# A change to a kernel

A Trainium2 kernel in raw Bass. Each change is traced through the code before it is run; then its result is given, and at the end why.

## The inputs

From the reference program:

~~~python
kernel_name = 'mk_perceiver_d1_seqx_r4_82c844'
~~~

The reference program's inputs, by name, type and shape:

~~~text
x: float32 [1, 256, 512]
ctx_2048: float32 [1, 4096, 512]
L0_xattn_Wq: float32 [512, 512]
L0_xattn_bq: float32 [512]
L0_xattn_Wkv: float32 [512, 1024]
L0_xattn_bkv: float32 [1024]
L0_xattn_Wp: float32 [512, 512]
L0_xattn_bp: float32 [512]
L0_attn_W_D_Q: float32 [512, 384]
L0_attn_W_U_Q: float32 [384, 2048]
L0_attn_W_Q_R: float32 [384, 1024]
L0_attn_W_D_KV: float32 [512, 128]
L0_attn_W_U_K: float32 [128, 2048]
L0_attn_W_K_R: float32 [512, 1024]
L0_attn_W_U_V: float32 [128, 2048]
L0_attn_W_O: float32 [2048, 512]
L0_ffn_w_gate: float32 [2048, 512]
L0_ffn_w_up: float32 [2048, 512]
L0_ffn_w_down: float32 [512, 2048]
~~~

## The kernel

This version passes the check below. Parts that the changes do not touch are left out, as marked.

~~~python
from contextlib import ExitStack
import math
import numpy as np
import concourse.bass as bass
from concourse import mybir
F32 = mybir.dt.float32
# ... lines 7 to 12 stand in the diff
P = 128
D = 512
N = 256
QT = N // P
M = 4096
KC = D // P
H, HD = 16, 32
G = 4
HG = H // G
TOK = 512
STEPS = M // TOK
SLOTS = 2 * HG
UNITS = H * QT
SCW = 1024
NCH = M // SCW
MAGIC = 12582912.0
# ... lines 29 to 33 left out
NH, DH, DR = 16, 128, 64
DCQ, DCV = 384, 128
QC = DCQ // P
I = 2048
IB = I // P
def build(nc, x, ctxT, wkv, bkvT, wq, bq, wp, bp, wdq, wuq, wqr, wdkv, wuk, wkr, wuv, wo,
          wg, wu, wd, ident, identb, rotate, cosT, sinT, had, out):
    with ExitStack() as es:
        sk_dram = nc.dram_tensor("key_scales", [G, P, P], F32).ap()
        ARENA = 208896 // 4
# ... lines 44 to 50 stand in the diff
            if len(shape) == 2:
                ap = ap.rearrange("p (a b) -> p a b", a=shape[0])
            elif len(shape) == 3:
                ap = ap.rearrange("p (a b c) -> p a b c", a=shape[0], b=shape[1])
            return ap
        def place(nbytes):
            off = top[0]
            top[0] += (nbytes + 31) // 32 * 32
            assert top[0] <= ARENA * 4, top[0]
            return off
        o_ctx = place(4 * KC * M)
        o_v32 = place(4 * M)
        o_skb = place(3 * 4 * M // 2)
        o_sc = place(2 * 4 * M)
        o_p = place(2 * M)
        o_pt = place(2 * M)
        o_kt = place(2 * 2 * M)
        o_vi = place(2 * 2 * M)
# ... lines 69 to 71 left out
        o_vb = place(2 * 2 * SCW)
        o_qt = place(2 * G * N)
        o_oall = place(4 * QT * D)
        EXTENTS = 2 + STEPS + 2 * (G - 1)
        def small(shape, dt=F32, name=[0]):
            name[0] += 1
            return es.enter_context(nc.sbuf_tensor(f"small{name[0]}", [P] + shape, dt))
        ctx16 = [at(o_ctx, [KC, M], F16), at(o_ctx + 2 * KC * M, [KC, M], F16)]
        stage = [at(o, [KC, TOK]) for o in (o_skb, o_skb + 8192, o_skb + 16384, o_p, o_pt)]
        wstage = [at(o_vb, [KC, P]), at(o_vb + 4 * D, [KC, P])]
# ... lines 82 to 89 stand in the diff
        k32 = at(o_k32, [2, TOK])
        kb = at(o_kb, [2, TOK], BF16)
        vb = at(o_vb, [2, SCW], BF16)
        qT = at(o_qt, [G, N], BF16)
        o_all = at(o_oall, [QT, D])
        wq_sb = at(o_sc, [KC, D])
        x_sb = at(o_sc + 8192, [QT, D])
        xn = at(o_sc + 12288, [QT, D])
        xnT = at(o_sc + 16384, [KC, N])
        q32 = at(o_sc + 20480, [QT, D])
        bq_sb = at(o_sc + 24576, [D])
        qb = at(o_sc + 26624, [QT, D], BF16)
        id32 = small([P])
        idb = small([P], BF16)
        bkv_sb = small([2 * G])
        stats = small([QT, 6])
        mv = small([QT, 2])
        rstd = small([QT])
        qmax = small([QT * H])
        sq = small([QT * H])
        nsq = small([QT * H])
        qinv = small([QT * H])
        xmax = small([EXTENTS])
        xunit = small([EXTENTS])
        xscale = small([EXTENTS])
        unscale = small([2 * 2, STEPS])
        skall = small([P])
        skT = small([P])
        kinv = small([H])
        vmax = small([STEPS])
        sv = small([G])
        vinv = small([G])
# ... lines 122 to 128 stand in the diff
        def sem(name):
            return es.enter_context(nc.semaphore(name))
        ld_ctx = [sem(f"ld_ctx{j}") for j in range(STEPS)]
        ld_wkv = [sem("ld_wk"), sem("ld_wv")]
        xst = sem("scale_steps")
        xwh, xwl = sem("weights_high"), sem("weights_low")
        xm, xr_, xs, xhi, xlo, xlu, xlp = (sem(n) for n in (
            "absmax_done", "absmax_spread", "split_scale", "high_parts", "low_parts", "scaled_by_pool",
            "low_parts_by_pool"))
        ld_x, ld_wq, ld_const, ld_bq = sem("ld_x"), sem("ld_wq"), sem("ld_const"), sem("ld_bq")
        ld_skb = [sem(f"ld_skb{b}") for b in range(3)]
        st_sk = sem("st_sk")
        chain = sem("dve_chain")
        achain = sem("act_chain")
        s_std, s_xn, s_xnT, s_xnTe, s_q, s_qb, s_qT, s_qTe = (sem(n) for n in (
            "std_done", "xn_done", "xnT_psum", "xnT_sbuf", "q_psum", "qb_done", "qT_psum", "qT_sbuf"))
        s_var = sem("var_done")
        kmax, kscale, kinvs = sem("k_max"), sem("k_scale"), sem("k_inverse")
        kproj, kevac, kx, kxu, kbr, kbt, kbe = (sem(n) for n in (
            "k_projected", "k_evacuated", "k_turned", "k_scaled", "k_rounded", "k_back", "k_stored"))
        vscale, vunit, kunit = sem("v_scales"), sem("v_units"), sem("k_units")
# ... lines 150 to 159 stand in the diff
        mla = {}
        for name, shape in (("dq", [KC, DCQ]), ("dkv", [KC, DCV]), ("kr", [KC, NH * DR]), ("qr", [QC, NH * DR]),
                            ("uk", [NH * DH]), ("uq", [QC, NH * DH]), ("uv", [NH * DH])):
            mla[name] = at(off, shape)
            off += 4 * int(np.prod(shape))
        assert off <= o_skb
        WCH = 2048
        wg32 = at(o_ctx + 8192, [KC, I])
        wu32 = at(o_ctx + 8192 + 32768, [KC, I])
# ... lines 169 to 198 left out
        assert rest + 24064 <= o_p and o_ctx + 73728 + 8192 <= o_skb
        qbT = at(o_p, [NH, N])
        v2 = at(o_p + 16384, [QT, NH * DH])
        kbT = at(o_p + 32768, [NH, N])
        qrT = at(o_p + 49152, [NH // 2, N])
        krT = at(o_p + 57344, [NH // 2, N])
        assert o_p + 65536 <= o_oall
        oT2 = qbT
        y_sb = at(o_p, [QT, I])
        ti = at(o_p + 16384, [QT, I], BF16)
        x1 = o_all
        nmax2 = small([2, QT])
        sum2 = small([2, QT])
        wsum = small([12])
        wmean = small([3])
        winv = small([3])
        amax = small([QT])
        ascale = small([QT])
        deq = small([3, QT])
        MEAN_AT = (0, 10)
        BF = 92
        ld_a = {n: sem("ld_w_" + n) for n in mla}
        ld_xr, ld_wp, ld_rope = sem("ld_xr"), sem("ld_wp"), sem("ld_rope")
        ld_wo, ld_g, ld_u = sem("ld_wo"), sem("ld_gate"), sem("ld_up")
        ld_d = [sem(f"ld_down{k}") for k in range(4)]
        oxt, oxe, wpp, oxp, x1s = (sem(n) for n in ("ox_turned", "ox_stored", "wp_scaled", "ox_projected", "x1_done"))
        pj, pja, pjd, rp, rpu = (sem(n) for n in ("job_done", "job_by_act", "job_by_dve", "rotated", "rope_done"))
        sc2, nb2, ex2, pn2, pt2, pe2, av2, as2, wo2 = (sem(n) for n in (
            "scores2", "bias2", "exp2", "p2_scaled", "p2_turned", "p2_stored", "av2", "av2_stored", "wo2_done"))
        xrb = sem("bias_in_residual")
        ones_s, wgs, wum = sem("ones_set"), sem("w_summed"), sem("w_mean")
        xis, xit, xie, gp, ga, gd = (sem(n) for n in (
            "xi_done", "xi_turned", "xi_stored", "gate_up_psum", "silu_done", "gated"))
        wdclip, wdm, wdsc, wdr, wdch, tern = (sem(n) for n in (
            "down_clipped", "down_mean_psum", "down_scale", "down_rounded", "pool_chain", "ternary_steps"))
        fwp, bfd, bfp = sem("butterflies_by_pool"), sem("butterfly_steps"), sem("butterfly_steps_by_pool")
        fw, ut, ue, hp, ye, tis, tit, tie, dn, fin, st_out = (sem(n) for n in (
# ... lines 236 to 242 left out
        def butterflies(eng, t, cols, mark, done):
            for stage in range(4):
# ... lines 245 to 247 left out
                eng.tensor_tensor(b[:, :, 0, :, cols], a[:, :, 0, :, cols], a[:, :, 1, :, cols],
                                  ALU.add).then_inc(mark, 1)
# ... lines 250 to 275 left out
        NJ = len(JOBS)
        KR0, QR0, UK0, UQ0, V0 = 2, 6, 10, 18, 26
        NROPE = NH // 2
        need_w = {0: ["dq"], 1: ["dkv"], KR0: ["kr"], QR0: ["qr"], UK0: ["uk"], UQ0: ["uq"], V0: ["uv"]}
        block = es.enter_context(nc.Block())
        SLOT_END = UNITS + 3
        V_LAG = 3
        PRE = STEPS + V_LAG
        def tasks(s):
# ... lines 285 to 293 stand in the diff
            return 2 + j
        def extent(e):
            if 2 <= e < 2 + STEPS:
                tok = slice((e - 2) * TOK, (e - 1) * TOK)
                return stage[(e - 2) % len(stage)], [part[:, :, tok] for part in ctx16]
            return wstage[e % 2], w16[e % 2]
        def weights_due(s):
            g, i = (s + SLOTS) // SLOTS, (s + SLOTS) % SLOTS
            if i == SLOTS // 2 - 2 and 1 <= g < G:
                return weights_extent(g, 1)
            if i == SLOTS - 2 and g + 1 < G:
# ... lines 305 to 307 left out
        def _(sp):
            sp.dma_start(x_sb, x.rearrange("(t p) d -> p t d", p=P)).then_inc(ld_x, 16)
            sp.dma_start(id32[:, :], ident).then_inc(ld_const, 16)
            sp.dma_start(idb[:, :], identb).then_inc(ld_const, 16)
# ... lines 312 to 324 left out
            for g in range(G):
                if g + 1 < G:
                    sp.wait_ge(kproj, STEPS * (g + 1))
                    if g:
                        sp.wait_ge(vtr, NCH * g)
# ... lines 330 to 332 left out
                sp.wait_ge(st_sk, 16 * (g + 1))
                for hh in range(HG):
                    for half in range(2):
                        n = skb_half(HG * g + hh, half)
                        if n == 0:
                            sp.wait_ge(xlo, ctx_extent(STEPS))
                            sp.wait_ge(xlp, STEPS)
                        if n >= 3:
# ... lines 341 to 347 stand in the diff
                        sp.wait_ge(vtr, NCH * (g + 1))
                        sp.dma_start(wstage[1], wkv[:, g + 1, 1]).then_inc(ld_wkv[1], 16)
            sp.wait_ge(vproj, STEPS * G)
            sp.wait_ge(vtr, NCH * G)
            sp.wait_ge(kbt, STEPS * G)
            sp.dma_start(xr, x.rearrange("(t p) d -> p t d", p=P)).then_inc(ld_xr, 16)
            sp.dma_start(wp_sb, wp).then_inc(ld_wp, 16)
            sp.dma_start(bp_sb, bp.partition_broadcast(P)).then_inc(ld_wp, 16)
            sp.wait_ge(vproj, STEPS * G)
            sp.wait_ge(vint, NCH * G)
# ... lines 358 to 365 stand in the diff
            sp.dma_start(had_sb, had).then_inc(ld_const, 16)
            sp.wait_ge(pj, UQ0)
            sp.dma_start(wg32, wg).then_inc(ld_g, 16)
            sp.wait_ge(pj, NJ)
            sp.wait_ge(rpu, NROPE)
            sp.dma_start(wo_sb, wo).then_inc(ld_wo, 16)
            sp.dma_start(wu32, wu).then_inc(ld_u, 16)
            for k in range(4):
# ... lines 374 to 385 left out
        def p_bank(u, q):
            return 5 if u >= UNITS - SLOTS and q % 2 else 4
        @block.tensor
        def _(pe):
# ... lines 390 to 407 left out
            def turn_queries():
                pe.wait_ge(s_qb, 1)
                pe.wait_ge(xs, ctx_extent(STEPS))
                for t in range(QT):
                    for g in range(G):
                        last = pe.transpose(ps[:, 2, :].bitcast(BF16)[:, (t * G + g) * P:(t * G + g + 1) * P],
                                            qb[:, t, g * P:(g + 1) * P], idb[:, :])
                last.then_inc(s_qT, 1)
            def project(g, t, ks):
# ... lines 417 to 426 left out
                tok = slice(j * TOK, (j + 1) * TOK)
# ... lines 428 to 462 left out
            def turn_back(g, j):
# ... lines 464 to 468 left out
                for b in range(4):
                    last = pe.transpose(ps[:, 6, :].bitcast(BF16)[:, b * P:(b + 1) * P],
                                        kb[:, n % 2, b * P:(b + 1) * P], idb[:, :])
# ... lines 472 to 479 left out
            def scores(u, c):
                h, t = u // QT, u % QT
                g, r = h // HG, 32 * (h % HG)
                n = u * NCH + c
                if u == 0 and c == 0:
                    pe.wait_ge(s_qTe, 1)
                if n >= 2:
                    pe.wait_ge(scu, n - 1)
                elif n == 1:
                    free(3)
                if c == 0:
# ... lines 491 to 509 stand in the diff
                h = u // QT
                g, r = h // HG, 32 * (h % HG)
                free(6)
                pe.wait_ge(tdve, u + 1)
# ... lines 514 to 520 stand in the diff
            def turn_values(g, c):
                free(6)
                pe.wait_ge(vint, NCH * g + c + 1)
                for b in range(8):
                    last = pe.transpose(ps[:, 6, :].bitcast(BF16)[:, b * P:(b + 1) * P],
                                        vb[:, c % 2, b * P:(b + 1) * P], idb[:, :])
                last.then_inc(vtr, 1)
                read[6] = (vst, NCH * g + c + 1)
            spread_max(0)
# ... lines 530 to 547 left out
            for s in range(SLOT_END):
                todo = tasks(s)
                now = 0 <= s < UNITS
                late = 0 <= s - 2 < UNITS
                g, t0 = todo[0] if todo else (0, None)
                first = s // SLOTS if now and s % SLOTS < 2 else None
# ... lines 554 to 558 left out
                if 0 <= s - 3 < UNITS:
# ... lines 560 to 574 left out
                if first is not None:
                    turn_values(first, 2 * (s % SLOTS))
# ... lines 577 to 585 left out
                if first is not None:
                    turn_values(first, 2 * (s % SLOTS) + 1)
# ... lines 588 to 595 left out
            for t in range(QT):
                pe.wait_ge(pvu, UNITS)
# ... lines 598 to 639 left out
            def scores2(h):
# ... lines 641 to 645 left out
                for t in range(QT):
                    o = ps[:, h % 2, t * N:(t + 1) * N]
                    q = slice(t * P, (t + 1) * P)
# ... lines 649 to 693 left out
            for t in range(QT):
                pe.wait_ge(xis, t + 1)
                for k in range(KC):
                    last = pe.transpose(ps[:, 4 + t, :].bitcast(BF16)[:, k * P:(k + 1) * P],
                                        xi[:, t, k * P:(k + 1) * P], idb[:, :])
# ... lines 699 to 729 left out
            def turn_ti(t):
                for half in range(2):
                    pe.wait_ge(tis, 2 * t + half + 1)
                    if t:
                        pe.wait_ge(tie, half + 1)
                    for b in range(8):
                        last = pe.transpose(ps[:, half, :].bitcast(BF16)[:, b * P:(b + 1) * P],
                                            ti[:, t, (8 * half + b) * P:(8 * half + b + 1) * P], idb[:, :])
# ... lines 738 to 757 left out
        def _(dve):
# ... lines 759 to 763 left out
            def round_to(dst, src, mark):
                dve.tensor_scalar(dst, src, MAGIC, -MAGIC, ALU.add, ALU.add).then_inc(mark, 1)
            def layernorm(src, dst, n, make=None):
# ... lines 767 to 772 left out
                dve.tensor_scalar(rstd[:, :], mv[:, :, 1], EPS, None, ALU.add).then_inc(s_var, 1)
                dve.wait_ge(s_std, n + 1)
                link(dve.reciprocal(rstd[:, :], rstd[:, :]))
                for t in range(QT):
                    dve.tensor_scalar(dst[:, t, :], src[:, t, :], mv[:, t, 0:1], rstd[:, t:t + 1],
                                      ALU.subtract, ALU.mult).then_inc(s_xn, 1)
            def round_queries():
                dve.wait_ge(ld_bq, 16)
                dve.wait_ge(s_q, QT)
                link(dve.tensor_tensor(q32, ps[:, 0:QT, :], bq_sb.unsqueeze(1).broadcast_to([P, QT, D]), ALU.add))
                link(dve.tensor_scalar(q32, q32, HD ** -0.5, None, ALU.mult))
                heads = q32.rearrange("p t (h d) -> p (t h) d", h=H)
                link(dve.tensor_reduce(qmax[:, :], heads, AX, ALU.max, apply_absolute_value=True))
                link(dve.tensor_scalar(sq[:, :], qmax[:, :], 1.0 / 127.0, 1e-8, ALU.mult, ALU.max))
                link(dve.reciprocal(qinv[:, :], sq[:, :]))
                dve.tensor_scalar(nsq[:, :], sq[:, :], -1.0, None, ALU.mult)
                link(dve.tensor_tensor(heads, heads, qinv[:, :].unsqueeze(2).broadcast_to([P, QT * H, HD]), ALU.mult))
                round_to(qb, q32, s_qb)
            def turned_keys(n):
                return ps[:, turn_bank(n), :].rearrange("p (a d) -> p a d", d=HD)
# ... lines 793 to 803 left out
            def key_scale(g, j):
# ... lines 805 to 807 left out
                dve.tensor_scalar(scale_place(j), scale_place(j), 1.0 / 127.0, 1e-8, ALU.mult,
# ... lines 809 to 814 left out
            def key_units(g, j):
# ... lines 816 to 819 left out
                dve.tensor_tensor(k32[:, n % 2, :].rearrange("p (a d) -> p a d", d=HD), turned_keys(n),
                                  kinv[:, :].unsqueeze(2).broadcast_to([P, H, HD]), ALU.mult).then_inc(kxu, 1)
            def max_values(g, j):
# ... lines 823 to 826 left out
                                  apply_absolute_value=True).then_inc(vabs, 1)
                if j == STEPS - 1:
                    dve.wait_ge(vabs, STEPS * (g + 1))
                    link(dve.tensor_reduce(sv[:, g:g + 1], vmax[:, :], AX, ALU.max))
                    link(dve.tensor_scalar(sv[:, g:g + 1], sv[:, g:g + 1], 1.0 / 127.0, 1e-8, ALU.mult, ALU.max))
                    dve.reciprocal(vinv[:, g:g + 1], sv[:, g:g + 1]).then_inc(vscale, 1)
            def scale_scores(u, c):
                h, n = u // QT, u * NCH + c
                half = skb_half(h, c // 2)
# ... lines 836 to 849 stand in the diff
            def score_max(u):
                dve.wait_ge(scu, (u + 1) * NCH)
                dve.tensor_reduce(mfin[:, u % 2:u % 2 + 1], smax[:, u % 2, :], AX, ALU.max).then_inc(mf, 1)
            def exp_bias(u):
# ... lines 854 to 880 stand in the diff
                dve.wait_ge(pv, u + 1)
                dve.tensor_scalar(o_all[:, t, h * HD:(h + 1) * HD], ps[:, 6, 0:HD], rinv[:, u:u + 1], None,
                                  ALU.mult).then_inc(pvu, 1)
            def absmax(e):
                if 2 <= e < 2 + STEPS:
                    dve.wait_ge(ld_ctx[e - 2], 16)
                elif e < 2:
                    dve.wait_ge(ld_wkv[e], 16)
# ... lines 889 to 896 left out
            def split_guard(e):
                dve.wait_ge(xst, 2 * e + 1)
                dve.tensor_scalar(xunit[:, e:e + 1], xunit[:, e:e + 1], TINY, 1.0 / F16_TOP, ALU.max,
                                  ALU.mult).then_inc(xst, 1)
            def split_inverse(e):
                dve.wait_ge(xst, 2 * e + 2)
                ins = dve.reciprocal(xscale[:, e:e + 1], xunit[:, e:e + 1])
                if 2 <= e < 2 + STEPS:
                    ins = dve.tensor_scalar(unscale[:, 0:2, e - 2], xunit[:, 0:2], xunit[:, e:e + 1], None, ALU.mult)
                elif e >= 2:
                    row = (e - STEPS) % 4
                    ins = dve.tensor_scalar(unscale[:, row, :], xunit[:, 2:2 + STEPS], xunit[:, e:e + 1], None, ALU.mult)
# ... lines 909 to 913 left out
            def low_part(e):
                src, (high, low) = extent(e)
                ks = slice(0, K_DVE if 2 <= e < 2 + STEPS else KC)
                dve.wait_ge(xhi, e + 1)
                dve.scalar_tensor_tensor(low[:, ks], src[:, ks], xscale[:, e:e + 1], high[:, ks], ALU.mult,
# ... lines 919 to 944 left out
                    absmax(weights_extent(1, 0))
                    round_queries()
                    split_scale(weights_extent(1, 0))
                max_values(0, i - V_LAG - 1)
            def prepare_output():
                dve.wait_ge(ld_wp, 32)
                dve.wait_ge(ld_xr, 16)
                for g in range(G):
# ... lines 953 to 958 stand in the diff
                now = 0 <= s < UNITS
                late = 0 <= s - 2 < UNITS
                g, t0 = todo[0] if todo else (0, 99)
                if now:
                    scale_scores(s, 0)
                key_max(g, t0 - 1)
                if 0 <= s - 3 < UNITS:
                    store_out(s - 3)
# ... lines 967 to 979 left out
                key_max(g, t0)
                if now:
                    score_max(s)
                key_scale(g, t0)
                if now:
                    exp_bias(s)
                key_inverse(g, t0)
                if weights_due(s) is not None:
# ... lines 988 to 996 stand in the diff
                    max_values(g, STEPS - 1)
                if s == UNITS + 1:
                    prepare_output()
            def residual(t):
                dve.wait_ge(oxp, t + 1)
                dve.wait_ge(xrb, QT)
                return dve.tensor_tensor(x1[:, t, :], ps[:, 2 + t, :], xr[:, t, :], ALU.add)
            layernorm(x1, xn2, 1, residual)
            def rope(r):
                raw = rope_raw(r)
                dve.wait_ge(rp, r + 1)
                link(dve.tensor_tensor(rtmp, ps[:, 6 + r % 2, :].rearrange("p (a b) -> p a b", a=2),
                                       sin_sb.unsqueeze(1).broadcast_to([P, 2, N]), ALU.mult))
                link(dve.tensor_tensor(raw, raw, cos_sb.unsqueeze(1).broadcast_to([P, 2, N]), ALU.mult))
                link(dve.tensor_tensor(raw, raw, rtmp, ALU.add))
# ... lines 1012 to 1024 left out
            def ternary(i):
# ... lines 1026 to 1032 left out
                if step == 0:
                    dve.tensor_scalar(w, w, winv[:, a:a + 1], MAGIC, ALU.mult, ALU.add).then_inc(tern, 1)
                elif step == 1:
                    dve.tensor_scalar(w, w, MAGIC + 1.0, MAGIC - 1.0, ALU.min, ALU.max).then_inc(tern, 1)
                else:
                    dve.tensor_scalar((wgb, wub)[a][k], w, -MAGIC, None, ALU.add).then_inc(tern, 1)
            def mean_of(a, total):
                link(dve.tensor_scalar(wmean[:, a:a + 1], total, 1.0 / (I * D), EPS, ALU.mult, ALU.max))
# ... lines 1041 to 1043 left out
            def clip_down(k):
                dve.wait_ge(wdch, k + 1)
                dve.tensor_scalar(wd32[k], wd32[k], MAGIC + 1.0, MAGIC - 1.0, ALU.min, ALU.max).then_inc(wdclip, 1)
            for i in range(NH + 3):
                h = i - 1
                if 0 <= h < NH:
                    dve.wait_ge(ex2, h + 1)
                    link(dve.reciprocal(sum2[:, h % 2, :], sum2[:, h % 2, :]))
                    for t in range(QT):
                        ins = dve.tensor_scalar(e2[:, h % 2, t, :], e2[:, h % 2, t, :], sum2[:, h % 2, t:t + 1],
                                                None, ALU.mult)
                    ins.then_inc(pn2, 1)
                if i < NH:
# ... lines 1057 to 1061 left out
                    dve.tensor_scalar(nmax2[:, i % 2, :], nmax2[:, i % 2, :], -DH ** -0.5, None,
                                      ALU.mult).then_inc(nb2, 1)
# ... lines 1064 to 1066 left out
                if 0 <= h < NH:
                    dve.wait_ge(av2, h + 1)
                    if h in MEAN_AT:
                        a = MEAN_AT.index(h)
                        link(dve.tensor_reduce(wmean[:, a:a + 1], ps[:, 4 + h % 2, N:N + 4], AX, ALU.add))
# ... lines 1072 to 1075 left out
            def scales_of(c):
                link(dve.tensor_scalar(amax[:, c], amax[:, c], EPS, 1.0 / 128.0, ALU.max, ALU.mult))
                link(dve.reciprocal(ascale[:, c], amax[:, c]))
            def to_units(src, t):
                return dve.tensor_scalar(src, src, ascale[:, t:t + 1], MAGIC, ALU.mult, ALU.add)
            def clip(dst, src):
                return dve.tensor_scalar(dst, src, MAGIC + 127.0, -MAGIC, ALU.min, ALU.add)
            def residual2(t):
                dve.wait_ge(wo2, QT * (NH - 1) + t + 1)
                return dve.tensor_tensor(x1[:, t, :], x1[:, t, :], ps[:, 6 + t, :], ALU.add)
            dve.wait_ge(wdm, 1)
            link(dve.tensor_reduce(wmean[:, 2:3], ps[:, 4, N:N + 4], AX, ALU.add))
# ... lines 1088 to 1094 left out
            scales_of(slice(0, QT))
# ... lines 1096 to 1100 left out
            for a in range(2):
                ins = dve.tensor_scalar(deq[:, a, :], amax[:, :], wmean[:, a:a + 1], None, ALU.mult)
# ... lines 1103 to 1106 left out
            def gated(n):
                t, c = n // 4, n % 4
                dve.wait_ge(ga, n + 1)
                dve.scalar_tensor_tensor(tt[0][:, t, c * 512:(c + 1) * 512], ps[:, 4 + n % 4, :],
                                         deq[:, 1, t:t + 1], sil[:, n % 4, :], ALU.mult, ALU.mult).then_inc(gd, 1)
            for t in range(QT):
# ... lines 1113 to 1115 left out
                butterflies(dve, t, slice(0, BF), bfd, fw)
            for t in range(QT):
                dve.wait_ge(ye, 4 * t + 4)
                link(dve.tensor_reduce(amax[:, t:t + 1], y_sb[:, t, :], AX, ALU.max, apply_absolute_value=True))
                scales_of(slice(t, t + 1))
                link(to_units(y_sb[:, t, :], t))
                for half in range(2):
                    part = slice(half * I // 2, (half + 1) * I // 2)
                    clip(ti[:, t, part], y_sb[:, t, part]).then_inc(tis, 1)
                link(dve.tensor_scalar(deq[:, 2, t:t + 1], amax[:, t:t + 1], wmean[:, 2:3], None, ALU.mult))
            for t in range(QT):
                dve.wait_ge(dn, t + 1)
                dve.scalar_tensor_tensor(x1[:, t, :], ps[:, 2 + t, :], deq[:, 2, t:t + 1], x1[:, t, :],
                                         ALU.mult, ALU.add).then_inc(fin, 1)
        @block.gpsimd
        def _(pool):
            def low_part(j):
# ... lines 1133 to 1135 left out
                pool.tensor_scalar(src, src, xscale[:, e:e + 1], 0.0, ALU.mult, ALU.add).then_inc(xlu, 1)
                pool.wait_ge(xlu, j + 1)
                pool.tensor_tensor(low, src, high, ALU.subtract).then_inc(xlp, 1)
            def split_weights(e):
# ... lines 1140 to 1144 left out
                pool.tensor_scalar(high, src, xscale[:, e:e + 1], 0.0, ALU.mult, ALU.add).then_inc(xwh, 1)
                pool.wait_ge(xwh, 2 * n + 1)
                pool.tensor_scalar(src, src, xscale[:, e:e + 1], 0.0, ALU.mult, ALU.add).then_inc(xwh, 1)
                pool.wait_ge(xwh, 2 * n + 2)
                pool.tensor_tensor(low, src, high, ALU.subtract).then_inc(xwl, 1)
            def round_keys(g, j):
# ... lines 1151 to 1155 left out
                pool.tensor_scalar(k, k, 1.0, MAGIC, ALU.mult, ALU.add).then_inc(kunit, 1)
# ... lines 1157 to 1159 left out
                pool.tensor_scalar(kb[:, n % 2, :], k, 1.0, -MAGIC, ALU.mult, ALU.add).then_inc(kbr, 1)
            def round_values(g, c):
                n = NCH * g + c
                v = v32[:, c * SCW:(c + 1) * SCW]
                pool.wait_ge(vscale, g + 1)
                pool.tensor_scalar(v, v, vinv[:, g:g + 1], MAGIC, ALU.mult, ALU.add).then_inc(vunit, 1)
# ... lines 1166 to 1170 left out
                pool.tensor_scalar(vb[:, c % 2, :], v, 1.0, -MAGIC, ALU.mult, ALU.add).then_inc(vint, 1)
# ... lines 1172 to 1175 left out
            split_weights(weights_extent(1, 0))
            for s in range(SLOT_END):
                split_weights(weights_due(s - 1))
                todo = tasks(s)
                if 0 <= s < UNITS and s % SLOTS == 0:
                    for c in range(3):
                        round_values(s // SLOTS, c)
                if todo:
                    round_keys(todo[0][0], todo[0][1] - 1)
# ... lines 1185 to 1197 stand in the diff
            for k in range(4):
                pool.wait_ge(wdclip, k + 1)
                pool.wait_ge(tern, 3 * (KC + (3 if k < 2 else 4)))
                pool.tensor_scalar(wdb[k], wd32[k], 1.0, -MAGIC, ALU.mult, ALU.add).then_inc(wdr, 1)
            for t in range(QT):
                pool.wait_ge(gd, 4 * t + 4)
                butterflies(pool, t, slice(BF, P), bfp, fwp)
        @block.scalar
        def _(act):
# ... lines 1207 to 1209 left out
            def store_latents():
                for t in range(QT):
                    act.wait_ge(s_xnT, t + 1)
                    act.activation(xnT[:, :, t * P:(t + 1) * P], ps[:, t, :].rearrange("p (k a) -> p k a", k=KC),
                                   ACT.Copy).then_inc(s_xnTe, 1)
            def store_queries():
                act.wait_ge(s_qT, 1)
                act.activation(qT.rearrange("p g (t a) -> p g t a", t=QT),
                               ps[:, 2, :].bitcast(BF16).rearrange("p (t g a) -> p g t a", t=QT, g=G),
                               ACT.Copy).then_inc(s_qTe, 1)
            def store_projection(g, t):
# ... lines 1221 to 1223 left out
                if t < STEPS:
# ... lines 1225 to 1227 left out
                    act.activation(k32[:, n % 2, :], ps[:, bank, :], ACT.Identity,
                                   scale=unscale[:, 2 * (g % 2), j:j + 1], bias=bkv_sb[:, g:g + 1]).then_inc(kevac, 1)
                else:
                    act.wait_ge(vproj, n + 1)
                    if g and j == 0:
                        act.wait_ge(vint, NCH * g)
                    act.activation(v32[:, j * TOK:(j + 1) * TOK], ps[:, bank, :], ACT.Identity,
                                   scale=unscale[:, 2 * (g % 2) + 1, j:j + 1],
                                   bias=bkv_sb[:, G + g:G + g + 1]).then_inc(vevac, 1)
            def store_keys(g, t):
                if 2 <= t <= STEPS + 1:
                    act.wait_ge(kbt, g * STEPS + t - 1)
                    if g >= 2 and t == 2:
                        act.wait_ge(scs, NCH * SLOTS * (g - 1))
                    act.activation(kT[:, g % 2, (t - 2) * TOK:(t - 1) * TOK],
                                   ps[:, 6, :].bitcast(BF16)[:, 0:TOK], ACT.Copy).then_inc(kbe, 1)
                if t == STEPS + 3:
                    act.wait_ge(skt, g + 1)
# ... lines 1246 to 1263 stand in the diff
                    act.wait_ge(pv, SLOTS * (g - 1))
                act.activation(vI[:, g % 2, 8 * c:8 * c + 8, :].rearrange("p a b -> p (a b)"),
                               ps[:, 6, :].bitcast(BF16), ACT.Copy).then_inc(vst, 1)
            def high_part(e):
                src, (high, low) = extent(e)
                act.wait_ge(xs, e + 1)
                act.activation(high, src, ACT.Copy, scale=xscale[:, e:e + 1]).then_inc(xhi, 1)
            def high_ctx(j):
                if j < STEPS:
# ... lines 1273 to 1281 left out
                if i <= STEPS + 1:
                    store_keys(0, i)
                if i >= V_LAG:
                    store_projection(0, STEPS + i - V_LAG)
                if i == STEPS:
                    store_keys(0, STEPS + 3)
            store_queries()
            for s in range(SLOT_END):
                todo = tasks(s)
# ... lines 1291 to 1298 stand in the diff
                    store_pT(s - 2, 1)
                if now and s % SLOTS < 2:
                    store_values(s // SLOTS, 2 * (s % SLOTS))
                if todo:
                    store_keys(*todo[0])
                if late:
                    store_pT(s - 2, 2)
                if now and s % SLOTS < 2:
                    store_values(s // SLOTS, 2 * (s % SLOTS) + 1)
# ... lines 1308 to 1313 left out
            for t in range(QT):
                act.wait_ge(oxt, t + 1)
                act.activation(oTx[:, :, t * P:(t + 1) * P], ps[:, t, :].rearrange("p (k a) -> p k a", k=G),
                               ACT.Copy).then_inc(oxe, 1)
            std(1)
            for t in range(QT):
                act.wait_ge(s_xnT, QT + t + 1)
                act.activation(xnT2[:, :, t * P:(t + 1) * P], ps[:, 4 + t, :].rearrange("p (k a) -> p k a", k=KC),
                               ACT.Copy).then_inc(s_xnTe, 1)
            def abs_sum(w, column):
                if column:
                    act.wait_ge(wgs, column)
                act.activation(junk, w, ACT.Abs, accum_out=wsum[:, column:column + 1]).then_inc(wgs, 1)
            for n in range(0, NJ, 2):
                dst, products = JOBS[n]
                act.wait_ge(pj, n + 1)
                if len(products) == 2:
                    act.activation(dst, ps[:, n % 6, :].rearrange("p (a b) -> p a b", a=2), ACT.Copy).then_inc(pja, 1)
                else:
                    act.activation(dst, ps[:, n % 6, :], ACT.Copy).then_inc(pja, 1)
# ... lines 1334 to 1336 left out
            for i in range(NH + 1):
                if i < NH:
# ... lines 1339 to 1341 left out
                    for t in range(QT):
                        ins = act.activation(e2[:, i % 2, t, :], ps[:, i % 2, t * N:(t + 1) * N], ACT.Exp,
                                             bias=nmax2[:, i % 2, t:t + 1], scale=DH ** -0.5,
                                             accum_out=sum2[:, i % 2, t:t + 1])
                    ins.then_inc(ex2, 1)
                h = i - 1
                if h >= 0:
# ... lines 1349 to 1351 left out
                    act.activation(pT2[:, h % 2, :, :], ps[:, 2 + h % 2, :].rearrange("p (a b) -> p a b", a=QT),
                                   ACT.Copy).then_inc(pe2, 1)
# ... lines 1354 to 1366 left out
            for t in range(QT):
                act.wait_ge(xit, t + 1)
                act.activation(xiT[:, :, t * P:(t + 1) * P],
                               ps[:, 4 + t, :].bitcast(BF16)[:, 0:D].rearrange("p (k a) -> p k a", k=KC),
                               ACT.Copy).then_inc(xie, 1)
            act.wait_ge(wum, 1)
            for n in range(QT * 4):
# ... lines 1374 to 1376 left out
                act.activation(sil[:, n % 4, :], ps[:, n % 4, :], ACT.Silu,
                               scale=deq[:, 0, n // 4:n // 4 + 1]).then_inc(ga, 1)
            def store_y(n):
                act.wait_ge(hp, n + 1)
                act.activation(y_sb[:, n // 4, (n % 4) * 512:(n % 4 + 1) * 512], ps[:, 6 + n % 2, :], ACT.Copy,
                               scale=I ** -0.5).then_inc(ye, 1)
            for n in range(8):
# ... lines 1384 to 1387 left out
                act.activation(uT[:, n % 2, :, :], ps[:, 4 + n % 2, :].rearrange("p (a b) -> p a b", a=4),
                               ACT.Copy).then_inc(ue, 1)
# ... lines 1390 to 1392 left out
            for t in range(QT):
                for half in range(2):
                    act.wait_ge(tit, 2 * t + half + 1)
                    act.activation(tiT[:, 8 * half:8 * half + 8, t * P:(t + 1) * P],
                                   ps[:, half, :].bitcast(BF16).rearrange("p (a b) -> p a b", a=8),
                                   ACT.Copy).then_inc(tie, 1)
def constants():
    f = np.float32
    inv = (1.0 / f(10000.0) ** (np.arange(0, DR, 2, dtype=f) / f(DR))).astype(f)
    ang = np.arange(N, dtype=f)[:, None] * inv[None, :]
    cos = np.concatenate([np.cos(ang)] * 4, -1).astype(f).T
    sin = np.concatenate([np.sin(ang)] * 4, -1).astype(f).T
    rotate = np.zeros((P, P), f)
# ... lines 1406 to 1410 left out
    had = np.ones((1, 1), f)
    while had.shape[0] < P:
        had = np.block([[had, had], [had, -had]])
    eye = np.eye(P, dtype=f)
    return dict(ident=eye, rotate=rotate, cosT=np.ascontiguousarray(cos), sinT=np.ascontiguousarray(sin), had=had)
def kernel(x, ctx_2048, L0_xattn_Wq, L0_xattn_bq, L0_xattn_Wkv, L0_xattn_bkv, L0_xattn_Wp, L0_xattn_bp,
# ... lines 1417 to 1421 left out
    def rows(w):
        w = np.asarray(w)
        return np.ascontiguousarray(w.reshape(-1, P, w.shape[-1]).transpose(1, 0, 2))
    c = constants()
    wkv = np.asarray(L0_xattn_Wkv).reshape(KC, P, 2, G, P).transpose(1, 3, 2, 0, 4)
    arrays = dict(
        x=np.asarray(x)[0], ctxT=np.ascontiguousarray(np.asarray(ctx_2048)[0].T),
        wkv=np.ascontiguousarray(wkv), bkvT=np.ascontiguousarray(np.asarray(L0_xattn_bkv).reshape(2 * G, P).T),
        wq=rows(L0_xattn_Wq), bq=np.asarray(L0_xattn_bq), wp=rows(L0_xattn_Wp), bp=np.asarray(L0_xattn_bp),
        wdq=rows(L0_attn_W_D_Q), wuq=rows(L0_attn_W_U_Q), wqr=rows(L0_attn_W_Q_R), wdkv=rows(L0_attn_W_D_KV),
        wuk=np.asarray(L0_attn_W_U_K), wkr=rows(L0_attn_W_K_R), wuv=np.asarray(L0_attn_W_U_V),
        wo=rows(L0_attn_W_O), wg=rows(np.asarray(L0_ffn_w_gate).T), wu=rows(np.asarray(L0_ffn_w_up).T),
        wd=rows(np.asarray(L0_ffn_w_down).T).reshape(P, 4, 2048), ident=c["ident"],
# ... lines 1435 to 1438 left out
    for name, a in arrays.items():
        a = np.ascontiguousarray(a)
        fed["in_" + name] = a
        ins[name] = nc.dram_tensor("in_" + name, a.shape, mybir.dt.from_np(a.dtype), kind="ExternalInput").ap()
# ... lines 1443 to 1446 left out
~~~

## The check

Each version is built for the chip and then run in the instruction-level simulator with its race detector on. The run must end, and the outputs must be finite and agree with the reference within bounds. A version can fail by a data race, a semaphore race, a deadlock, NaN or inf, wrong values, a read of memory that it has not written, or a refusal by the build. The simulator fills memory that was never written with NaN and refuses most reads of bytes that still belong to an earlier tile.

## Change 1, to the kernel above

~~~diff
--- before.py
+++ after.py
@@ -7,6 +7,7 @@
 BF16 = mybir.dt.bfloat16
 F16 = mybir.dt.float16
 I32 = mybir.dt.int32
+I16 = mybir.dt.int16
 ALU = mybir.AluOpType
 ACT = mybir.ActivationFunctionType
 AX = mybir.AxisListType.X
@@ -44,7 +45,7 @@
         arena = es.enter_context(nc.sbuf_tensor("arena", [P, ARENA], F32))
         top = [0]
         def at(off, shape, dt=F32):
-            n = int(np.prod(shape)) * (2 if dt in (BF16, F16) else 4)
+            n = int(np.prod(shape)) * (2 if dt in (BF16, F16, I16) else 4)
             ap = arena[:, off // 4:(off + n) // 4]
             if dt != F32:
                 ap = ap.bitcast(dt)
@@ -82,8 +83,8 @@
         v32 = at(o_v32, [M])
         skb = at(o_skb, [3, M // 2])
         sc = at(o_sc, [2, M])
-        p_int = at(o_p, [M], BF16)
-        pT = at(o_pt, [32, P], BF16)
+        p16 = [at(o_sc + 4 * M * b, [M], I16) for b in range(2)]
+        pT = [at(o, [32, P], BF16) for o in (o_p, o_pt)]
         kT = at(o_kt, [2, M], BF16)
         vI = at(o_vi, [2, 32, P], BF16)
         w16 = [[at(o_wkv + 1024 * (2 * v + part), [KC, P], F16) for part in range(2)] for v in range(2)]
@@ -122,7 +123,6 @@
         smax = small([2, NCH])
         mfin = small([2])
         ebias = small([2])
-        rsum = small([UNITS, 2])
         rtot = small([UNITS])
         rinv = small([UNITS])
         ps = es.enter_context(nc.psum_tensor("ps", [P, 8, 512], F32))
@@ -150,10 +150,9 @@
         vproj, vevac, vabs, vint, vtr, vst = (sem(n) for n in (
             "v_projected", "v_evacuated", "v_absmax", "v_rounded", "v_turned", "v_stored"))
         skt, sktE = sem("sk_turned"), sem("sk_evacuated")
-        scs, scu, mf, eb, ex, pr = (sem(n) for n in (
-            "scores_psum", "scores_scaled", "max_done", "exp_bias", "exp_done", "p_rounded"))
-        prs, prp = sem("p_shifted_by_pool"), sem("p_rounded_by_pool")
-        rt, ri = sem("sum_done"), sem("sum_inverse")
+        scs, scu, mf, eb, ex = (sem(n) for n in (
+            "scores_psum", "scores_scaled", "max_done", "exp_bias", "exp_done"))
+        ri = sem("sum_inverse")
         tp, tdve, tact, pv, pvu = (sem(n) for n in (
             "p_turned", "pT_by_dve", "pT_by_act", "pv_psum", "pv_used"))
         off = o_ctx
@@ -285,9 +284,10 @@
             g = (s + SLOTS) // SLOTS
             i = (s + SLOTS) % SLOTS
             return [(g, 2 * i), (g, 2 * i + 1)] if g < G else []
-        POOL_FROM = UNITS - SLOTS
         def skb_half(h, half):
             return 2 * h + half
+        def keys_of(c):
+            return (c + NCH // 2) % NCH
         def weights_extent(g, v):
             return v if g == 0 else STEPS + 2 * g + v
         def ctx_extent(j):
@@ -341,7 +341,7 @@
                             h3, f3 = (n - 3) // 2, (n - 3) % 2
                             sp.wait_ge(scu, NCH * (2 * h3 + 1) + 2 * f3 + 2)
                         src = sk_dram[g].rearrange("(h t) p -> h (t p)", h=HG)[
-                            hh:hh + 1, half * (M // 2):(half + 1) * (M // 2)]
+                            hh:hh + 1, (1 - half) * (M // 2):(2 - half) * (M // 2)]
                         sp.dma_start(skb[:, n % 3], src.partition_broadcast(P)).then_inc(ld_skb[n % 3], 16)
                     if hh == 1 and g + 1 < G:
                         sp.wait_ge(vproj, STEPS * (g + 1))
@@ -358,8 +358,7 @@
             for name, src in (("dq", wdq), ("dkv", wdkv), ("kr", wkr), ("qr", wqr), ("uk", wuk), ("uq", wuq), ("uv", wuv)):
                 sp.dma_start(mla[name], src).then_inc(ld_a[name], 16)
             sp.wait_ge(scu, UNITS * NCH)
-            sp.wait_ge(pr, 2 * UNITS)
-            sp.wait_ge(prp, UNITS - POOL_FROM)
+            sp.wait_ge(tp, 4 * UNITS)
             sp.dma_start(cos_sb, cosT).then_inc(ld_rope, 16)
             sp.dma_start(sin_sb, sinT).then_inc(ld_rope, 16)
             sp.dma_start(rot_sb, rotate).then_inc(ld_rope, 16)
@@ -491,19 +490,17 @@
                     pe.wait_ge(kbe, (g + 1) * STEPS)
                 for b in range(2):
                     last = pe.matmul(ps[:, 2 * (n % 2) + b, :], qT[r:r + HD, g, t * P:(t + 1) * P],
-                                     kT[r:r + HD, g % 2, c * SCW + b * 512:c * SCW + (b + 1) * 512],
+                                     kT[r:r + HD, g % 2, keys_of(c) * SCW + b * 512:keys_of(c) * SCW + (b + 1) * 512],
                                      start=True, stop=True)
                 last.then_inc(scs, 1)
             def turn_p(u, q):
-                if q % 2 == 0:
-                    pe.wait_ge(pr, 2 * u + q // 2 + 1)
-                if q == 3 and u >= POOL_FROM:
-                    pe.wait_ge(prp, u - POOL_FROM + 1)
+                if q == 0:
+                    pe.wait_ge(ex, u + 1)
                 bank = p_bank(u, q)
                 free(bank)
                 for b in range(8):
                     last = pe.transpose(ps[:, bank, :].bitcast(BF16)[:, b * P:(b + 1) * P],
-                                        p_int[:, (8 * q + b) * P:(8 * q + b + 1) * P], idb[:, :])
+                                        p16[u % 2].bitcast(BF16)[:, (8 * q + b) * P:(8 * q + b + 1) * P], idb[:, :])
                 last.then_inc(tp, 1)
                 read[bank] = (tact, 3 * u + q) if q else (tdve, u + 1)
             def values(u):
@@ -514,7 +511,7 @@
                 pe.wait_ge(tact, 3 * u + 3)
                 pe.wait_ge(vst, NCH * (g + 1))
                 for b in range(32):
-                    last = pe.matmul(ps[:, 6, 0:HD], pT[:, b, :], vI[:, g % 2, b, r:r + HD],
+                    last = pe.matmul(ps[:, 6, 0:HD], pT[u % 2][:, b, :], vI[:, g % 2, b, r:r + HD],
                                      start=(b == 0), stop=(b == 31))
                 last.then_inc(pv, 1)
                 read[6] = (pvu, u + 1)
@@ -836,14 +833,14 @@
                 dve.wait_ge(ld_skb[half % 3], 16 * (half // 3 + 1))
                 dve.wait_ge(scs, n + 1)
                 if c == 0 and u >= 2:
-                    dve.wait_ge(pr, 2 * (u - 1))
-                    if u - 2 >= POOL_FROM:
-                        dve.wait_ge(prp, u - 1 - POOL_FROM)
+                    dve.wait_ge(ex, u - 1)
+                if c >= 2 and u >= 2:
+                    dve.wait_ge(tp, 4 * (u - 2) + 2 * (c - 1))
                 if c == 0 and u < 2:
                     dve.wait_ge(s_qT, 1)
                 a = (c % 2) * SCW
                 dve.tensor_tensor_reduce(
-                    sc[:, u % 2, c * SCW:(c + 1) * SCW],
+                    sc[:, u % 2, keys_of(c) * SCW:(keys_of(c) + 1) * SCW],
                     ps[:, 2 * (n % 2):2 * (n % 2) + 2, :].rearrange("p a b -> p (a b)"),
                     skb[:, half % 3, a:a + SCW], 1.0, -3.0e38, ALU.mult, ALU.max,
                     smax[:, u % 2, c:c + 1]).then_inc(scu, 1)
@@ -854,27 +851,19 @@
                 i = (u % QT) * H + u // QT
                 dve.wait_ge(mf, u + 1)
                 if u >= 2:
-                    dve.wait_ge(ex, 2 * (u - 1))
+                    dve.wait_ge(ex, u - 1)
                 dve.tensor_scalar(ebias[:, u % 2:u % 2 + 1], mfin[:, u % 2:u % 2 + 1], nsq[:, i:i + 1], LN255,
                                   ALU.mult, ALU.add).then_inc(eb, 1)
-            def exp_sum(u):
-                dve.tensor_tensor(rtot[:, u:u + 1], rsum[:, u, 0:1], rsum[:, u, 1:2], ALU.add).then_inc(rt, 1)
             def out_scale(u):
-                dve.wait_ge(rt, u + 1)
+                dve.wait_ge(ex, u + 1)
                 dve.reciprocal(rinv[:, u:u + 1], rtot[:, u:u + 1]).then_inc(ri, 1)
-            def round_p(u, half):
-                dve.wait_ge(ex, 2 * u + half + 1)
-                if u:
-                    dve.wait_ge(tp, 4 * (u - 1) + 2 * half + 2)
-                part = slice(half * M // 2, (half + 1) * M // 2 - (M // 4 if half and u >= POOL_FROM else 0))
-                round_to(p_int[:, part], sc[:, u % 2, part], pr)
             def store_pT(u, q):
                 n = 4 * u + q
                 dve.wait_ge(tp, n + 1)
-                if u:
-                    dve.wait_ge(pv, u)
-                dve.tensor_copy(pT[:, 8 * q:8 * q + 8, :].rearrange("p a b -> p (a b)").bitcast(I32),
-                                ps[:, p_bank(u, q), :].bitcast(I32)).then_inc(tdve, 1)
+                if u >= 2:
+                    dve.wait_ge(pv, u - 1)
+                dve.tensor_copy(pT[u % 2][:, 8 * q:8 * q + 8, :].rearrange("p a b -> p (a b)"),
+                                ps[:, p_bank(u, q), :].bitcast(I16)).then_inc(tdve, 1)
             def store_out(u):
                 h, t = u // QT, u % QT
                 dve.wait_ge(ri, u + 1)
@@ -953,6 +942,7 @@
                     dve.tensor_scalar(wp_sb[:, g, :], wp_sb[:, g, :], sv[:, g:g + 1], None, ALU.mult).then_inc(wpp, 1)
                 for t in range(QT):
                     dve.tensor_tensor(xr[:, t, :], xr[:, t, :], bp_sb, ALU.add).then_inc(xrb, 1)
+                dve.wait_ge(tp, 4 * UNITS)
                 dve.memset(ones, 1.0).then_inc(ones_s, 1)
             for s in range(SLOT_END):
                 todo = tasks(s)
@@ -988,9 +978,6 @@
                     absmax(weights_due(s))
                 key_units(g, t0)
                 if 0 <= s - 1 < UNITS:
-                    round_p(s - 1, 0)
-                    round_p(s - 1, 1)
-                    exp_sum(s - 1)
                     out_scale(s - 1)
                 max_values(g, t0 - STEPS)
                 if t0 == 2 * STEPS - 2:
@@ -1185,13 +1172,6 @@
                     round_keys(todo[0][0], todo[0][1])
                 if 0 <= s < UNITS and s % SLOTS == 0:
                     round_values(s // SLOTS, 3)
-            for u in range(POOL_FROM, UNITS):
-                part = slice(3 * M // 4, M)
-                pool.wait_ge(ex, 2 * u + 2)
-                pool.tensor_scalar(sc[:, u % 2, part], sc[:, u % 2, part], 1.0, MAGIC, ALU.mult, ALU.add).then_inc(prs, 1)
-                pool.wait_ge(prs, u - POOL_FROM + 1)
-                pool.wait_ge(tp, 4 * u)
-                pool.tensor_scalar(p_int[:, part], sc[:, u % 2, part], 1.0, -MAGIC, ALU.mult, ALU.add).then_inc(prp, 1)
             pool.wait_ge(wdsc, 1)
             for k in range(4):
                 pool.tensor_scalar(wd32[k], wd32[k], winv[:, 2:3], MAGIC, ALU.mult, ALU.add).then_inc(wdch, 1)
@@ -1246,18 +1226,17 @@
                     if g:
                         act.wait_ge(st_sk, 16 * g)
                     act.activation(skT[:, :], ps[:, 6, 0:P], ACT.Copy).then_inc(sktE, 1)
-            def exponentials(u, half):
+            def exponentials(u):
                 i = (u % QT) * H + u // QT
                 act.wait_ge(eb, u + 1)
-                part = sc[:, u % 2, half * (M // 2):(half + 1) * (M // 2)]
-                act.activation(part, part, ACT.Exp, bias=ebias[:, u % 2:u % 2 + 1],
-                               scale=sq[:, i:i + 1], accum_out=rsum[:, u, half:half + 1]).then_inc(ex, 1)
+                act.activation(p16[u % 2], sc[:, u % 2, :], ACT.Exp, bias=ebias[:, u % 2:u % 2 + 1],
+                               scale=sq[:, i:i + 1], accum_out=rtot[:, u:u + 1]).then_inc(ex, 1)
             def store_pT(u, q):
                 act.wait_ge(tp, 4 * u + q + 1)
-                if u:
-                    act.wait_ge(pv, u)
-                act.activation(pT[:, 8 * q:8 * q + 8, :].rearrange("p a b -> p (a b)"),
-                               ps[:, p_bank(u, q), :].bitcast(BF16), ACT.Copy).then_inc(tact, 1)
+                if u >= 2:
+                    act.wait_ge(pv, u - 1)
+                act.activation(pT[u % 2][:, 8 * q:8 * q + 8, :].rearrange("p a b -> p (a b)"),
+                               ps[:, p_bank(u, q), :].bitcast(I16), ACT.Copy).then_inc(tact, 1)
             def store_values(g, c):
                 act.wait_ge(vtr, NCH * g + c + 1)
                 if g >= 2 and c == 0:
@@ -1291,8 +1270,7 @@
                 now = 0 <= s < UNITS
                 late = 0 <= s - 2 < UNITS
                 if 0 <= s - 1 < UNITS:
-                    exponentials(s - 1, 0)
-                    exponentials(s - 1, 1)
+                    exponentials(s - 1)
                 if todo:
                     store_projection(*todo[0])
                 if late:
~~~

### Trace

1. Inventory of the hunks, in order.
- `I16` is added, and `at` counts 2 bytes for it.
- `p_int` (o_p) goes. `p16[b]` is int16 [4096] at `o_sc + 4*M*b`. `pT` becomes two buffers, at o_p and o_pt.
- `rsum` goes. So do semaphores `pr`, `prs`, `prp`, `rt`.
- `POOL_FROM` goes and `keys_of(c)` is added. SP loads the skb halves swapped.
- SP waits `tp >= 4*UNITS` before `cos_sb`.
- PE: `scores` reads kT through `keys_of`. `turn_p` waits on `ex` and reads `p16` as BF16. `values` reads `pT[u % 2]`.
- DVE: new waits and destination in `scale_scores`, new waits in `exp_bias` and `out_scale`, `round_p` and `exp_sum` removed, `store_pT` converting from I16, and a `tp` wait before `memset(ones)`.
- Pool: the rounding loop is removed.
- ACT: one exponential per unit, int16 out, sum to `rtot`. `store_pT` reads I16.

2. Bytes. `sc[:, b, :]` covers o_sc+16384b to +16384. `p16[b]` is 4096*2 = 8192 bytes, the lower half of the same row. Each `pT` is 32*128*2 = 8192 bytes, exactly the `2*M` placed at o_p and at o_pt. No placement grows; `rsum` only shrinks the smalls.

3. Does the exponential destroy input that it has not read? `act.activation(p16[u % 2], sc[:, u % 2, :], ...)` writes element i at byte 2i and reads it at byte 4i. Element 1000 is written at byte 2000, over input 500, which has been consumed. The write pointer never passes the read pointer in an ascending stream. ScalarE runs one element per cycle per lane, with no two-port split as on VectorE. This closes.

4. Key order. `keys_of` gives c=0→2, 1→3, 2→0, 3→1. PE reads kT at keys_of(c)*1024, and DVE writes sc at the same place. skb: c=0 and 1 use `skb_half(h, 0)`, now loaded from `(1-0)*(M//2)`, the upper 2048 keys, with a=0 then 1024. That matches key chunks 2 and 3. c=2,3 use half 1, from 0 to 2047. The product uses matching scales. Is kT complete when chunk 2 is read first? `pe.wait_ge(kbe, (g + 1) * STEPS)` under c == 0 covers all eight steps.

5. skb reuse. SP waits `scu >= NCH*(2*h3+1)+2*f3+2`. For n=3: h3=0, f3=0, giving 6: unit 1, c=0 and c=1 scaled. Both readers of buffer 0 are units 0 and 1 with c<2, so the count still fits the issue order. The last n is 31: h3=14, f3=0, 4*29+2 = 118, unit 29 through c=1. It fits.

6. sc against `p16`. Unit u=2 has b=0.
- c=0 writes elements 2048..3071, bytes 8192..12287. The last reader is exponential 0; `dve.wait_ge(ex, u - 1)` asks for 1, which is exactly it. c=1 follows under the same wait.
- c=2 writes bytes 0..4095, which hold p16 elements 0..2047, turns q=0 and q=1. The wait is `tp >= 4*0+2 = 2`. Both are done.
- c=3 writes bytes 4096..8191, turns q=2 and q=3; `tp >= 4`.

At u=17 the counts are ex 16, tp 62 and 64; at u=31, ex 30, tp 118 and 120. Units 0 and 1 have no such predecessor; `s_qT` still guards the old query data in that area. Closed by the two new waits.

7. Does exponential u itself overwrite p16 of u-2? It waits `eb >= u+1`, which follows `mf`, which follows `scu >= 4(u+1)`. scu for c=3 was signalled after `tp >= 4(u-2)+4`. The chain orders it.

8. The small DVE buffers lost `pr`. `smax[:, u % 2]` is rewritten at c=0 of u after ex u-1, which implies eb u-1 and mf u-1, so `score_max(u-2)` has finished. `mfin` follows in the same chain. `ebias` is read by exponential u-2, and `dve.wait_ge(ex, u - 1)` covers it. `rtot[:, u]` is written by ACT once, and `out_scale` waits ex u+1. Exactly one increment of ex per unit now exists, so counts and waits agree.

9. `turn_p(u, 0)` waits ex u+1, and q=1..3 follow on PE. Operand width: p16 as BF16, 128 columns per block, 8 blocks, 1024 two-byte elements into one bank. The Trainium skill (PSUM page) says such a transpose overwrites and writes aligned pairs in place for even runs, in the input dtype uncast. The bit patterns 0..255 are bf16 subnormals or tiny normals, never NaN. The skill does not say separately that subnormals survive; the uncast transfer is the available support.

10. Evacuation. `ps[:, bank, :].bitcast(I16)` is 1024 elements, converted to bf16 in SBUF. Integers up to 255 are exact in bf16's eight significant bits. PSUM reads may take any dtype at element alignment. The narrow write is in SBUF, so the PSUM write rule does not apply.

11. Values. The exponential peaks near 255 through LN255, well inside int16. The ScalarE tables page says the accumulator adds the fp32 results, so `rtot` is the unrounded sum, as the two `rsum` halves were. Rounding now rests on the fp32 to int16 conversion rather than on MAGIC. The Trainium skill does not say whether that rounds to nearest; truncation would bias every weight. This stays an open risk.

12. pT. Writers of unit u wait `pv >= u-1` for u >= 2, which is values u-2, the last reader of `pT[u % 2]`. u=2 asks 1, u=31 asks 30. `values` waits tdve u+1 and tact 3u+3, unchanged, so each buffer is full. Is the first write to o_p safe against `stage[3]`? SP waits `xlo` and `xlp >= STEPS` before the first skb load. DVE waits for that load in unit 0, and ACT inherits it through eb. The stage readers are finished.

13. Could the earlier tp wait deadlock? In slot s DVE now needs tp 4(s-2)+4 at c=3, where the old `round_p(s-1, 1)` needed the same 4(s-2)+4 = 4s-4 at the slot's end. PE turns s-2 in slot s. Its inputs are ex s-1 (ACT slot s-1), bank 4 released by tdve for q=0, and tact after that. ACT's exponential s-1 needs only eb from DVE slot s-1. Its `store_keys` waits on keys t0-2, whose units were made in the previous slot. `scores(s, 3)` needs only scu 4s+2, through c=1. DVE needs store_pT(s-2, 0) before c=2, and PE needs turns before anything fed by DVE's late key work. Those interleavings stand in left-out lines, so no cycle is shown and none is excluded in full.

14. Tail. In slot UNITS+1, `tp >= 128` before the memset needs turns of unit 31, which PE issues in that slot from stores in that same slot, again partly unseen. SP's `tp >= 128` implies every ex, so both the sc reads and the p16 reads are finished before `cos_sb`. `oTx` on ACT follows `pvu >= UNITS`, hence all values. The removed Pool loop leaves Pool waiting on `wdsc`, a late DVE mark.

15. Weighing. No race or miscount appears in the printed lines. Remaining risks are the int16 rounding mode, the unseen slot interleaving, and an unknown builder rule on the int16 output with an accumulator. The riskiest new access is the write of sc chunks 0 and 1 over p16, closed by `dve.wait_ge(tp, 4 * (u - 2) + 2 * (c - 1))`. The forecast is a pass.

Verdict before the run: it passes the check (chance of passing: 80 in 100).

### Result

The version passed the check. It also gave the right result on a Trainium2 chip.

## Why change 1 passed

A near version failed with a data race:

~~~text
RaceCondition: Single-core race (core 0)
WRITE(arena) without proper synchronization with prior op READ(arena) which is PE instruction #3447, but this WRITE is only synchronized with PE instructions through #3444.
Prior Instruction I-4385 :  PE Matmult out=[dt.bfloat16@ps_set+5376:[[8192, 128], [1, 128]]] in=[dt.bfloat16@small2_set:[[128, 128], [1, 128]], dt.bfloat16@arena_set+62720:[[104448, 128], [1, 128]]] start_tensor_calc=True stop_tensor_calc=True is_transpose=True tile_size=(128, 128) tile_position=(0, 0) 
Current Instruction I-6665 : DVE Memset out=[dt.float32@arena_set+31360:[[52224, 128], [1, 128]]] mode=Const constant=1065353216  update:S[ones_set]++1
~~~

From that version to this one:

~~~diff
--- before.py
+++ after.py
@@ -943,4 +943,5 @@
                 for t in range(QT):
                     dve.tensor_tensor(xr[:, t, :], xr[:, t, :], bp_sb, ALU.add).then_inc(xrb, 1)
+                dve.wait_ge(tp, 4 * UNITS)
                 dve.memset(ones, 1.0).then_inc(ones_s, 1)
             for s in range(SLOT_END):
~~~

The weakest place is the tail, where `ones` reuses score memory. The old `p_int` lay outside `sc`; now PE transposes read `p16` inside it. `ones` starts at fp32 element 31360, byte 125440. With `o_sc` at 106496, that is 18944 bytes in, or 2560 past the start of `p16[1]`: int16 element 1280, block 10.

The near version's message names exactly this read: bf16 offset 62720 is the same byte, and output 5376 is bank 5, block 2, so it is q=1, b=2 of the last odd unit, 31. PE #3444 is likely the last transpose of q=0, whose `tp` 125 DVE had awaited. The wait missing there is `dve.wait_ge(tp, 4 * UNITS)`. Its 128 increments cover all four turns of unit 31, so the memset follows every `p16` read. In the kernel before the change, `round_p` on DVE itself read those `sc` bytes, and the transposes read `p_int`.

The rule comes from the message: a write needs synchronization with the prior read, here on another engine. The skill pages agree that engines synchronize only through semaphores. Earlier reuse is held by `dve.wait_ge(tp, 4 * (u - 2) + 2 * (c - 1))`. Removing the tail wait on a chip: not run.

The trace in hindsight. Step 6 closed the main loop: at u=31 the waits are ex 30, tp 118 and 120, as recounted. Step 14 met the deciding wait but weighed it only as a possible deadlock; it never asked which `p16` bytes `ones` overwrites, and step 15 ranked another access riskiest. The placement of `ones` is in left-out lines; only the message gives it. Steps 13 and 14 rested partly on left-out slot lines, and step 3 assumed an ascending stream without a page for ScalarE. The result settles that no deadlock occurs, that the build takes the int16 output with `accum_out`, and, through the chip run, that the int16 conversion and the bf16 transposes of small bit patterns give a right result. It does not tell the rounding mode.

To carry over. When a change moves a matmul or transpose operand into memory that a later phase reuses, recheck every later writer of those bytes, tail memsets included, against the last reader's completion count on its new engine.
